# A change to a kernel

A Trainium2 kernel in raw Bass. Each change is traced through the code before it is run; then its result is given, and at the end why.

## The inputs

From the reference program:

~~~python
kernel_name = 'mk_gnn_preln_d2_gnn_r64_96c50f'
~~~

The reference program's inputs, by name, type and shape:

~~~text
x: float32 [50000, 128]
src: int32 [12500]
dst: int32 [12500]
edge_attr_128: float32 [12500, 128]
edge_weight1: float32 [12500, 1]
L0_gnn_W_in: float32 [128, 128]
L0_gnn_b_in: float32 [128]
L0_gnn_Wq: float32 [2, 128, 128]
L0_gnn_bq: float32 [2, 128]
L0_gnn_Wk: float32 [2, 128, 128]
L0_gnn_bk: float32 [2, 128]
L0_gnn_Wv: float32 [2, 128, 128]
L0_gnn_bv: float32 [2, 128]
L0_gnn_We: float32 [2, 1, 128]
L0_gnn_Wskip: float32 [2, 128, 128]
L0_gnn_bskip: float32 [2, 128]
L0_gnn_Wbeta: float32 [2, 384, 1]
L0_gnn_bn_gamma: float32 [2, 128]
L0_gnn_bn_beta: float32 [2, 128]
L1_gnn_u: float32 [64, 128]
L1_gnn_W1a: float32 [256, 256]
L1_gnn_b1a: float32 [256]
L1_gnn_W1b: float32 [256, 128]
L1_gnn_b1b: float32 [128]
L1_gnn_W2a: float32 [384, 256]
L1_gnn_b2a: float32 [256]
L1_gnn_W2b: float32 [256, 128]
L1_gnn_b2b: float32 [128]
~~~

## The kernel

This version passes the check below. Parts that the changes do not touch are left out, as marked.

~~~python
from collections import namedtuple
from contextlib import ExitStack, contextmanager
import concourse.bass as bass
from concourse import mybir
ALU = mybir.AluOpType
ACT = mybir.ActivationFunctionType
F32 = mybir.dt.float32
I32 = mybir.dt.int32
NODES, EDGES, D, HEADS, LAYERS = 50000, 12500, 128, 4, 2
HD = D // HEADS
TILE, TILES = 125, 4
CH = TILE * TILES
NCHUNK, ECHUNK = NODES // CH, EDGES // CH
# ... lines 14 to 22 left out
def made(k):
    return k + AHEAD + 1
def pipeline(eng, n, unroll, stages, peel=0):
    head = max(lag for lag, _ in stages) + peel
    turns = (n - head) // unroll
    def peeled(t):
        for lag, stage in stages:
            if 0 <= t - lag < n:
                stage(t - lag, (t - lag) % unroll, (t - lag) // unroll)
    for t in range(head):
        peeled(t)
    with eng.Fori(0, turns) as i:
        for s in range(unroll):
            for lag, stage in stages:
                d = head + s - lag
                stage(unroll * i + d, d % unroll, i + d // unroll)
    for t in range(head + unroll * turns, n + head - peel):
        peeled(t)
# ... lines 41 to 46 left out
def phase(nc, name, also=()):
# ... lines 48 to 56 left out
    with ExitStack() as ctx:
        yield Group(
            sb=lambda n, s, d=F32: ctx.enter_context(nc.sbuf_tensor(f"{name}_{n}", s, d)),
            ps=lambda n, s=(128, 512): ctx.enter_context(nc.psum_tensor(f"{name}_{n}", list(s), F32)),
            stage=lambda n: sem(n, AHEAD),
            count=lambda n: sem(n),
            loaded=lambda n, u: [sem(f"{n}{s}") for s in range(u)],
            stored=lambda n, u: [sem(f"{n}{s}", 16) for s in range(u)],
# ... lines 65 to 68 left out
def hold(sp, seen, sem, value):
    sp.wait_ge(sem, value)
    sp.sem_inc(seen, 1)
def rows_of(table, row0):
    return table[bass.ds(row0, CH), :].rearrange("(p j) f -> p (j f)", j=TILES)
def cols_of(table, col0, n=CH):
    return table[:, bass.ds(col0, n)]
# ... lines 76 to 84 left out
def flat(buf, q):
    return buf[:, q].rearrange("p j f -> p (j f)")
def tile_cols(t, j, ordered):
    return t[:, j:CH:TILES] if ordered else t[:, j * TILE:(j + 1) * TILE]
def by_tile(ps):
    return ps[:, 0:CH].rearrange("f (j p) -> f j p", j=TILES)
def in_order(t, ordered):
    return t.rearrange("f (p j) -> f j p", j=TILES) if ordered else t.rearrange("f (j p) -> f j p", j=TILES)
def prepare(nc, a, w, scratch, early):
    with phase(nc, "prep") as ph, nc.Block() as block:
        loaded, ones_made, pool_made = ph.count("loaded"), ph.count("ones_made"), ph.count("pool_made")
# ... lines 96 to 112 left out
        def _(sp):
            def load(dst, src):
# ... lines 115 to 136 left out
        def _(act):
            def load(dst, src):
# ... lines 139 to 208 left out
        def _(pe):
            pe.wait_ge(loaded, all_loaded)
            pe.wait_ge(ones_made, 8)
            for l in range(LAYERS):
                last = pe.transpose(ps[:, l * D:(l + 1) * D], w.Wskip[:, l], w.ident[:])
# ... lines 214 to 218 left out
            for h in range(2):
                last = pe.matmul(psg[:, 300 + h:301 + h], w2u[:, h * 128:(h + 1) * 128], ucol[:], start=True, stop=True)
            last.then_inc(pe_made, 1)
def norm_stats(dve, x, st, stats_made):
    for j in range(x.shape[1]):
        last = dve.bn_stats(st[:, j], x[:, j])
    last.then_inc(stats_made, 1)
def norm_aggr(dve, st, mv, stats_seen, aggr_made):
    dve.sem_inc(stats_seen, 1)
    for j in range(st.shape[1]):
        last = dve.bn_aggr(mv[:, j], st[:, j])
# ... lines 230 to 232 left out
def norm_relu(act, xn, x, rstd, nb, sem):
    for j in range(x.shape[1]):
        last = act.activation(xn[:, j], x[:, j], ACT.Relu, bias=nb[:, j:j + 1], scale=rstd[:, j:j + 1])
    last.then_inc(sem, 1)
def to_T(pe, ps, rows, ident, sem):
    for j in range(TILES):
        last = pe.transpose(ps[:, j * TILE:(j + 1) * TILE], rows[:, j], ident[0:TILE, 0:TILE])
    last.then_inc(sem, 1)
def to_rows(pe, ps, t, ident, ordered, sem):
    for j in range(TILES):
        last = pe.transpose(ps[0:TILE, j * D:(j + 1) * D], tile_cols(t, j, ordered), ident[:])
    last.then_inc(sem, 1)
def first_layer_in(nc, a, w, scratch, early, edge):
    U, X, DST, SRC, BY_ACT = 6, 18, 4, 5, (0, 2)
    chunks = NCHUNK + 2 * ECHUNK
    rounds = chunks // U
    with phase(nc, "first", (early.written, early.flagged)) as ph:
        index = ph.sb("index", [TILE, 2, 2, TILES], I32)
        x = ph.sb("x", [TILE, X, TILES, D])
        xn = ph.sb("xn", [TILE, 2, TILES, D])
        st = ph.sb("st", [TILE, 2, TILES, 6])
        mv = ph.sb("mv", [TILE, 2, U * TILES, 2])
        rstd, nb = (ph.sb(n, [TILE, 2, U * TILES]) for n in ("rstd", "nb"))
        ve, half_bits, guess_bits = ph.sb("ve", [TILE, U * TILES]), ph.sb("half_bits", [TILE, U * TILES], I32), ph.sb("guess_bits", [TILE, U * TILES], I32)
        root, part = ph.sb("root", [TILE, 2, U * TILES]), ph.sb("part", [TILE, 2, U * TILES])
        h0, sig = ph.sb("h0", [128, 2, CH]), ph.sb("sig", [128, 2, CH])
        h1, y = ph.sb("h1", [128, DST, CH]), ph.sb("y", [128, SRC, CH])
        cont, ywn = ph.sb("cont", [128, 2, CH]), ph.sb("ywn", [128, CH])
        psT, psW, psX, psZ = ([ph.ps(f"{n}{s}") for s in range(2)] for n in ("psT", "psW", "psX", "psZ"))
        x_loaded = ph.loaded("x_loaded", X)
# ... lines 263 to 286 left out
        with nc.Block() as block:
            @block.sync
            def _(sp):
                ph.start(sp)
                def load(k):
# ... lines 292 to 332 left out
            def _(pool):
                def fetch(k):
# ... lines 335 to 337 left out
                    end, half = (q - 2) // 2, q % 2
# ... lines 339 to 349 left out
            def _(dve):
# ... lines 351 to 356 left out
                def stats(k):
# ... lines 358 to 360 left out
                def aggr(k):
# ... lines 362 to 371 left out
                def newton(i):
                    def step(k):
                        if k % U != U - 1:
                            return
                        s = k // U % 2
                        guess = root[:, i - 1] if i else guess_bits[:].bitcast(F32)
                        after(dve.tensor_tensor(part[:, 0], ve[:], guess, ALU.mult))
                        after(dve.scalar_tensor_tensor(out=part[:, 1], in0=part[:, 0], scalar=-0.5, in1=guess, op0=ALU.mult, op1=ALU.mult))
                        if i == 2:
                            dve.wait_ge(m.xn, made(k - 2 * U))
                        after(dve.scalar_tensor_tensor(out=rstd[:, s] if i == 2 else root[:, i], in0=part[:, 1], scalar=1.5, in1=guess,
                                                       op0=ALU.add, op1=ALU.mult))
                        if i == 2:
                            dve.scalar_tensor_tensor(out=nb[:, s], in0=mv[:, s, :, 0], scalar=-1.0, in1=rstd[:, s],
                                                     op0=ALU.mult, op1=ALU.mult).then_inc(m.nb, 1)
# ... lines 387 to 407 left out
                def ystats(k):
# ... lines 409 to 424 left out
            def _(pe):
                def turn(k):
# ... lines 427 to 443 left out
            def _(act):
                def make_xn(k):
# ... lines 446 to 508 left out
def dense_second(nc, a, w, scratch, edge):
    U = 8
    with phase(nc, "second") as ph:
# ... lines 512 to 516 left out
        sig = ph.sb("sig", [128, 2, CH])
# ... lines 518 to 535 left out
        def edges(stage, unit=4):
            def step(k, q, r):
                if k % unit == 0:
                    c = k // unit
                    stage(c, c % 2, c // 2)
            return step
        with nc.Block() as block:
            @block.sync
            def _(sp):
                ph.start(sp)
                sp.dma_start(src[:], a["src"].rearrange("(p t) -> p t", t=NCHUNK)).then_inc(src_loaded, 16)
                def load(t, q, r):
# ... lines 548 to 614 left out
            def _(dve):
# ... lines 616 to 633 left out
                def ystats(k, q, r):
                    dve.wait_ge(m.y, made(k))
                    dve.bn_stats(w.ystats[:, k * 6:k * 6 + 6], y[:, k % 6]).then_inc(m.ystats, 1)
                def spread(c, s, r):
# ... lines 638 to 662 left out
            def _(pe):
                def turn(k, q, r):
# ... lines 665 to 680 left out
def dense_last(nc, a, w, scratch, out):
    U = 8
    with phase(nc, "last") as ph:
# ... lines 684 to 689 left out
        xn = ph.sb("xn", [TILE, 2, TILES, D])
# ... lines 691 to 693 left out
        rstd = ph.sb("rstd", [TILE, 4, TILES])
        nb = ph.sb("nb", [TILE, 4, TILES])
        g = ph.sb("g", [128, 2, CH])
        hid = ph.sb("hid", [128, 4, 2, CH])
        o = ph.sb("o", [TILE, U, TILES, D])
        psR = [ph.ps(f"psR{s}") for s in range(2)]
        psT, psE = ph.ps("psT"), ph.ps("psE")
        psH = [ph.ps(f"psH{h}") for h in range(2)]
        psO = [ph.ps(f"psO{s}") for s in range(2)]
        y_loaded, x_loaded = ph.loaded("y_loaded", 4), ph.loaded("x_loaded", 4)
# ... lines 704 to 712 left out
        def edges(stage, unit=4):
            def step(k, q, r):
                if q % unit == 0:
                    stage(2 * r + q // unit, q // unit, r)
            return step
        with nc.Block() as block:
            @block.sync
            def _(sp):
                ph.start(sp)
                def load(t, q, r):
# ... lines 723 to 752 left out
            def _(act):
# ... lines 754 to 757 left out
                def make_xn(k, q, r):
                    act.wait_ge(m.nb, made(k))
                    act.wait_ge(m.xT, made(k - 2))
                    norm_relu(act, xn[:, q % 2], x1[:, q], rstd[:, q % 4], nb[:, q % 4], m.xn)
                def make_g(k, q, r):
                    act.wait_ge(m.xT, made(k))
                    act.wait_ge(m.hidden, made(k - 2))
                    act.activation(g[:, q % 2], psT[:, 0:CH], ACT.Identity).then_inc(m.g, 1)
                def make_hid0(k, q, r):
                    act.wait_ge(m.hidden, made(k))
                    act.wait_ge(m.o_ps, made(k - 4))
                    act.activation(hid[:, q % 4, 0], psH[0][:, 0:CH], ACT.Relu, bias=w.b2u[:, 0:1]).then_inc(m.hid0, 1)
                def edges_bn(c, s, r):
                    act.wait_ge(e_loaded[s], 48 * r + 48)
                    act.wait_ge(e.h3, made(c - 2))
                    act.activation(eact[:, s], eyn[:, s], ACT.Relu, bias=w.bn[:, 1:2], scale=w.bn_neg[:]).then_inc(e.bn, 1)
                pipeline(act, NCHUNK, U, [(9, make_hid0), (7, make_g), (5, make_xn), (0, bn), (3, edges(edges_bn))])
            @block.gpsimd
            def _(pool):
                def add_h2(k, q, r):
                    pool.wait_ge(x_loaded[q // 2], 64 * r + 64)
                    pool.wait_ge(m.x1, made(k - 4))
                    pool.tensor_tensor(xh[:, q % 4], xin[:, q], hin[:, q], ALU.add).then_inc(m.xh, 1)
                def make_rstd(k, q, r):
                    pool.wait_ge(m.aggr, made(k))
                    pool.wait_ge(m.xn, made(k - 4))
                    pool.tensor_tensor(ve[:, q % 4], mv[:, q % 4, :, 1], w.eps[0:TILE, 0:TILES], ALU.add).then_inc(m.eps, 1)
                    pool.wait_ge(m.eps, made(k))
                    pool.tensor_tensor(rstd[:, q % 4], ve[:, q % 4], w.power[0:TILE, 0:TILES], ALU.pow).then_inc(m.rstd, 1)
                def add_bias(k, q, r):
# ... lines 788 to 792 left out
            def _(dve):
                def make_x1(k, q, r):
# ... lines 795 to 799 left out
                    dve.tensor_tensor(flat(x1, q), psR[q % 2][0:TILE], flat(xh, q % 4), ALU.add).then_inc(m.x1, 1)
                def stats(k, q, r):
                    dve.wait_ge(m.x1, made(k))
                    dve.wait_ge(m.aggr, made(k - 4))
                    norm_stats(dve, x1[:, q], st[:, q % 4], m.stats)
                def aggr(k, q, r):
                    dve.wait_ge(m.stats, made(k))
                    dve.wait_ge(m.xn, made(k - 4))
                    norm_aggr(dve, st[:, q % 4], mv[:, q % 4], m.seen, m.aggr)
                def bias(k, q, r):
                    dve.wait_ge(m.rstd, made(k))
                    dve.wait_ge(m.xn, made(k - 4))
                    norm_bias(dve, nb[:, q % 4], mv[:, q % 4], rstd[:, q % 4], m.nb)
                def make_hid1(k, q, r):
                    dve.wait_ge(m.hidden, made(k))
                    dve.wait_ge(m.o_ps, made(k - 4))
                    dve.tensor_scalar(hid[:, q % 4, 1], psH[1][:, 0:CH], w.b2u[:, 1:2], 0.0, ALU.add, ALU.max).then_inc(m.hid1, 1)
                def make_o(k, q, r):
# ... lines 818 to 821 left out
                    dve.tensor_tensor(flat(o, q), psO[q % 2][0:TILE], flat(x1b, q), ALU.add).then_inc(m.o, 1)
# ... lines 823 to 826 left out
                def edges_rows(c, s, r):
                    dve.wait_ge(e.turned, made(c))
                    dve.wait_ge(e_stored[s], 32 * r + 16)
                    dve.tensor_tensor(flat(erows, s), psE[0:TILE], flat(exd, s), ALU.add).then_inc(e.rows, 1)
                pipeline(dve, NCHUNK, U, [(4, edges(edges_h3)), (6, edges(edges_rows)), (9, make_hid1), (4, bias), (2, make_x1), (11, make_o), (2, stats), (2, aggr)])
            @block.tensor
            def _(pe):
                def turn(k, q, r):
                    pe.wait_ge(m.bn, made(k))
                    pe.wait_ge(m.x1, made(k - 2))
                    to_rows(pe, psR[q % 2], act1[:, q % 2], w.ident, False, m.turned)
                def turn_back(k, q, r):
                    pe.wait_ge(m.xn, made(k))
                    pe.wait_ge(m.g, made(k - 1))
                    to_T(pe, psT, xn[:, q % 2], w.ident, m.xT)
                def hidden(k, q, r):
                    pe.wait_ge(m.g, made(k))
                    pe.wait_ge(m.hid0, made(k - 1))
                    pe.wait_ge(m.hid1, made(k - 1))
                    for h in range(2):
                        last = pe.matmul(psH[h][:, 0:CH], w.W2a[:, 0, h * 128:(h + 1) * 128], g[:, q % 2], start=True, stop=True)
                    last.then_inc(m.hidden, 1)
                def output(k, q, r):
                    pe.wait_ge(m.hid0, made(k))
                    pe.wait_ge(m.hid1, made(k))
                    pe.wait_ge(m.o, made(k - 2))
                    for j in range(TILES):
                        for h in range(2):
                            last = pe.matmul(psO[q % 2][0:TILE, j * D:(j + 1) * D], tile_cols(hid[:, q % 4, h], j, False), w.W2b[:, h],
                                             start=(h == 0), stop=(h == 1))
                    last.then_inc(m.o_ps, 1)
                def turn_edges(c, s, r):
                    pe.wait_ge(e.h3, made(c))
                    pe.wait_ge(e.rows, made(c - 1))
                    to_rows(pe, psE, eh3[:, s], w.ident, True, e.turned)
# ... lines 862 to 867 stand in the diff
    pool.sem_inc(seen, 1)
    for j in range(TILES):
        pool.indirect_dma_start(rows[:, j], None, table, bass.IndirectOffsetOnAxis(index[:, j:j + 1], 0),
                                bounds_check=table.shape[0] - 1, oob_is_err=False).then_inc(sem, 16)
def scatter_ends(pool, seen, table, rows, index, sem):
    pool.sem_inc(seen, 1)
    for j in range(TILES):
        pool.indirect_dma_start(table, bass.IndirectOffsetOnAxis(index[:, j:j + 1], 0), rows[:, j], None,
                                bounds_check=table.shape[0] - 1, oob_is_err=False).then_inc(sem, 16)
def steps(n, stages):
    for t in range(min(0, min(lag for lag, _ in stages)), n + max(lag for lag, _ in stages)):
        for lag, stage in stages:
            if 0 <= t - lag < n:
                stage(t - lag)
def weight_row(a, k):
    return a["edge_weight1"][k * CH:(k + 1) * CH, :].rearrange("e o -> o e")
def compact_flags(scratch):
    t = scratch.ct[0:1, 0:CH + 1]
    return bass.AP(t.tensor, t.offset, [[CH, ECHUNK], [1, CH + 1]])
# ... lines 887 to 890 left out
def attention(nc, a, w, scratch, l, edge):
    U, C = 4, ECHUNK
    with phase(nc, f"att{l}") as ph:
        hd, hs = edge.hd, edge.hs
        ew = ph.sb("ew", [1, U, CH])
        qs, prod = ph.sb("qs", [128, 2, CH]), ph.sb("prod", [128, 2, CH])
        sel = ph.sb("sel", [128, C, 128])
# ... lines 898 to 901 left out
        fwd, bwd, run, ex, wt = (ph.sb(n, [128, CH]) for n in ("fwd", "bwd", "run", "ex", "wt"))
# ... lines 903 to 905 left out
        vs, pv = qs, prod
        ewb = run_cont[:, :, 0:CH]
        o, sig, dx = (ph.sb(n, [128, 2, CH]) for n in ("o", "sig", "dx"))
        yd = edge.hs
        kj = dx
        bank = [ph.ps(f"bank{i}") for i in range(8)]
        psQ, psK, psS, psT = bank[0:2], bank[2:4], bank[4], bank[5]
        psV, psB = bank[0:2], bank[2:4]
        psX, psZ = [bank[4], bank[6]], [bank[5], bank[7]]
        ew_loaded, ewb_loaded, cont_loaded = (ph.loaded(n, U) for n in ("ew_loaded", "ewb_loaded", "cont_loaded"))
        win_loaded, made_first = ph.count("win_loaded"), ph.count("made_first")
        idx = ph.sb("idx", [TILE, C, TILES], I32)
        idx_loaded, moved = ph.loaded("idx_loaded", U), ph.loaded("moved", U)
        if l == 0:
# ... lines 920 to 927 stand in the diff
        LAST = C - 1
        with nc.Block() as block:
            @block.sync
            def _(sp):
                ph.start(sp)
                sp.wait_ge(made_first, 1)
                for h in range(HEADS):
                    sp.dma_start(cont[32 * h:32 * h + C], compact_flags(scratch)).then_inc(win_loaded, 16)
                def load_index(k):
                    q = k % U
                    if k >= U:
                        hold(sp, ph.seen, idx_loaded[q], 16 * (k // U))
                    sp.dma_start(idx[:, k], index_slot(scratch.src_row if l else scratch.end_index, k * CH)).then_inc(idx_loaded[q], 16)
                def store_hd(k):
                    sp.dma_start(cols_of(scratch.hdT, k * CH), hd[:, k]).then_inc(hd_stored, 16)
                def load_weights_wide(k):
                    q = k % U
                    hold(sp, ph.seen, m.kj, made(k - U))
                    sp.dma_start(ewb[:, q], weight_row(a, k).to_broadcast([128, CH])).then_inc(ewb_loaded[q], 16)
                def load_weight(k):
                    q = k % U
                    hold(sp, ph.seen, m.v, made(k - U))
                    sp.dma_start(ew[:, q], weight_row(a, k)).then_inc(ew_loaded[q], 16)
                def load_cont(k):
                    q = k % U
                    hold(sp, ph.seen, m.yn, made(k - U))
                    if k < U:
                        hold(sp, ph.seen, m.kj, made(LAST))
                    sp.dma_start(run_cont[:, q], cont_window(scratch, k * CH)).then_inc(cont_loaded[q], 16)
                def store_yd(k):
                    hold(sp, ph.seen, m.yn, made(k))
                    sp.dma_start(cols_of(scratch.ydT, k * CH), yd[:, k]).then_inc(yd_stored, 16)
                steps(C, [(0, load_index), (0, load_weights_wide)] + [(0, store_hd)] * l)
                if l == 1:
                    sp.wait_ge(counted, 1)
                    sp.dma_start(scratch.rcnt.rearrange("o (c e) -> (o c) e", e=CH), bwd[0:C]).then_inc(rcnt_stored, 16)
                steps(C, [(0, load_weight), (0, load_cont)] + [(4, store_yd)] * l)
# ... lines 965 to 970 stand in the diff
            def _(pe):
                def turn(k):
                    pe.wait_ge(moved[k % U], 16 * TILES * (k // U + 1))
                    pe.wait_ge(m.hs, made(k - 1))
                    to_T(pe, psT, rows[:, k % U], w.ident, m.xT)
                def query_key(k):
                    s = k % 2
                    if l == 1:
                        pe.wait_ge(m.hs, made(k))
                    pe.wait_ge(m.qs, made(k - 2))
# ... lines 981 to 986 stand in the diff
                def value(k):
                    if k < 2:
                        pe.wait_ge(m.kj, made(LAST))
                        pe.wait_ge(m.qs, made(LAST))
                    pe.wait_ge(ew_loaded[k % U], 16 * (k // U + 1))
                    pe.wait_ge(m.vs, made(k - 2))
                    pe.matmul(psV[k % 2][:, 0:CH], w.Wv[:, l], hs[:, k], start=True, stop=False)
                    pe.matmul(psV[k % 2][:, 0:CH], w.We[:, l], ew[:, k % U], start=False, stop=True).then_inc(m.v, 1)
                def spread(k):
                    pe.wait_ge(m.weight, made(0))
                    pe.wait_ge(m.pv, made(k - 2))
                    pe.matmul(psB[k % 2][:, 0:CH], sel[:, k], wt[:], start=True, stop=True).then_inc(m.spread, 1)
                def skip(k):
                    pe.wait_ge(m.dx, made(k - 2))
                    pe.wait_ge(m.sig, made(k - 2))
                    pe.matmul(psX[k % 2][:, 0:CH], w.Wskip[:, l], hd[:, k], start=True, stop=True)
                    pe.matmul(psZ[k % 2][:, 0:CH], w.gate_h[:, l], hd[:, k], start=True, stop=False).then_inc(m.xz, 1)
# ... lines 1004 to 1010 stand in the diff
                pool.memset(cont[:], 0.0).then_inc(made_first, 1)
                if l == 0:
                    pool.iota(er[:], [[CH, C], [1, TILES], [0, MAPW]], base=NODES, channel_multiplier=TILES).then_inc(made_first, 1)
                    pool.wait_ge(made_first, 2)
                def fetch(k):
                    q = k % U
                    pool.wait_ge(idx_loaded[q], 16 * (k // U) + 16)
                    pool.wait_ge(m.xT, made(k - U))
                    gather(pool, ph.seen, rows[:, q], scratch.h2, idx[:, k], moved[q])
                def scatter(k):
                    q = k % U
                    pool.wait_ge(idx_loaded[q], 16 * (k // U) + 16)
                    scatter_ends(pool, ph.seen, scratch.node_map, er[:, k], idx[:, k], moved[q])
                steps(C, [(0, fetch if l else scatter)])
            @block.scalar
            def _(act):
                def source(k):
                    act.wait_ge(m.xT, made(k))
                    act.activation(by_edge(hs[:, k]), by_tile(psT), ACT.Identity).then_inc(m.hs, 1)
                def query(k):
# ... lines 1031 to 1036 stand in the diff
                    act.activation(vs[:, k % 2], psV[k % 2][:, 0:CH], ACT.Identity, bias=w.bv[:, l:l + 1]).then_inc(m.vs, 1)
                def gate(k):
# ... lines 1039 to 1045 stand in the diff
            @block.vector
            def _(dve):
                n = 0
                def after(ins):
                    nonlocal n
                    n += 1
                    ins.then_inc(compact, 1)
                    dve.wait_ge(compact, n)
                def product(k):
                    s = k % 2
                    dve.wait_ge(ewb_loaded[k % U], 16 * (k // U + 1))
                    dve.wait_ge(m.qk, made(k))
                    dve.scalar_tensor_tensor(out=kj[:, s], in0=ewb[:, k % U], scalar=w.We_col[:, l:l + 1], in1=psK[s][:, 0:CH],
                                             op0=ALU.mult, op1=ALU.add).then_inc(m.kj, 1)
                    dve.wait_ge(m.kj, made(k))
                    dve.wait_ge(m.qs, made(k))
                    dve.wait_ge(m.score, made(k - 2))
                    dve.scalar_tensor_tensor(out=prod[:, s], in0=kj[:, s], scalar=w.bk[:, l:l + 1], in1=qs[:, s],
                                             op0=ALU.add, op1=ALU.mult).then_inc(m.prod, 1)
# ... lines 1065 to 1074 left out
                def prepare(k):
# ... lines 1076 to 1095 left out
                    elif k == 8:
                        dve.tensor_scalar(near_mask[:], near[:], -1.0, BIG, ALU.add, ALU.mult)
                        dve.tensor_scalar(through_mask[:], through[:], -1.0, BIG, ALU.add, ALU.mult)
                        for z, none in ((zmax, -BIG), (zsum, 0.0)):
                            dve.memset(z[:, 0, 31:32], none)
                            last = dve.memset(z[:, 1, 0:1], none)
                        after(last)
                    elif k == 9:
                        after(dve.tensor_tensor(ind[:], w.ident[:, 0:32], w.ident[:, 32:64], ALU.add))
# ... lines 1105 to 1121 left out
                steps(C, [(0, product), (0, prepare)] + [(0, count)] * l)
                score = psS[:, 0:CH]
                dve.wait_ge(m.score, made(LAST))
                if l == 1:
                    dve.wait_ge(rcnt_stored, 16)
                after(dve.tensor_tensor_scan(fwd[:], apart[:, 0:CH], score, -BIG, ALU.add, ALU.max))
# ... lines 1128 to 1132 left out
                dve.tensor_tensor(run[:], score, run[:], ALU.subtract).then_inc(shifted, 1)
# ... lines 1134 to 1142 left out
                dve.tensor_tensor(wt[:], ex[:], bwd[:], ALU.mult).then_inc(m.weight, 1)
                def weigh(k):
                    s = k % 2
                    dve.wait_ge(m.spread, made(k))
                    dve.wait_ge(m.vs, made(k))
                    dve.tensor_tensor(pv[:, s], psB[s][:, 0:CH], vs[:, s], ALU.mult).then_inc(m.pv, 1)
                def total(k):
                    s, q = k % 2, k % U
                    dve.wait_ge(cont_loaded[q], 16 * (k // U + 1))
                    dve.wait_ge(m.gated, made(k - 2))
                    dve.wait_ge(m.pv, made(k))
                    dve.wait_ge(m.o, made(k - 1))
                    dve.tensor_tensor_scan(o[:, s], run_cont[:, q, 0:CH], pv[:, s], o[:, 1 - s, CH - 1:CH] if k else 0.0,
                                           ALU.mult, ALU.add).then_inc(m.o, 1)
                def combine(k):
                    s, q = k % 2, k % U
                    dve.wait_ge(m.xz, made(k))
                    dve.wait_ge(m.o, made(k))
                    dve.scalar_tensor_tensor(out=dx[:, s], in0=psX[s][:, 0:CH], scalar=w.bskip[:, l:l + 1], in1=o[:, s],
                                             op0=ALU.add, op1=ALU.subtract).then_inc(m.dx, 1)
                    dve.wait_ge(m.sig, made(k))
                    dve.wait_ge(m.dx, made(k))
                    dve.tensor_tensor(dx[:, s], sig[:, s], dx[:, s], ALU.mult).then_inc(m.gx, 1)
                    dve.wait_ge(m.gx, made(k))
                    dve.tensor_tensor(dx[:, s], dx[:, s], o[:, s], ALU.add).then_inc(m.y, 1)
                    dve.wait_ge(m.y, made(k))
# ... lines 1169 to 1174 stand in the diff
    N2 = 2 * TILES
    with phase(nc, "elast") as ph:
# ... lines 1177 to 1192 stand in the diff
        psT = [ph.ps(f"psT{s}") for s in range(2)]
# ... lines 1194 to 1203 stand in the diff
        with nc.Block() as block:
            @block.sync
            def _(sp):
                ph.start(sp)
                def load(k, q, r):
                    hold(sp, ph.seen, m.stats, made(k - U))
                    sp.dma_start(si[:, q], index_slot(scratch.src_row, k * CH)).then_inc(idx_loaded[q], 16)
                    hold(sp, ph.seen, m.xb, made(k - U))
# ... lines 1212 to 1219 stand in the diff
                    sp.dma_start(rcnt[:, q], run_row(scratch.rcnt, k * CH)).then_inc(run_loaded[q], 16)
                def load_ends(k, q, r):
# ... lines 1222 to 1228 stand in the diff
                    pool.wait_ge(idx_loaded[q], 16 * r + 16)
                    pool.wait_ge(m.xn, made(k - U))
                    gather(pool, ph.seen, x[:, q, TILES:N2], scratch.x1, si[:, q], moved[q])
                def place(k, q, r):
# ... lines 1233 to 1239 stand in the diff
            def _(dve):
                dve.memset(tot[:, 1, CH - 1:CH], 0.0).then_inc(m.init, 1)
                dve.wait_ge(m.init, made(0))
                def stats(k, q, r):
                    dve.wait_ge(moved[q], per * r + per)
                    dve.wait_ge(x_loaded[q], 16 * r + 16)
                    dve.wait_ge(m.aggr, made(k - U))
                    norm_stats(dve, x[:, q], st[:, q], m.stats)
                def aggr(k, q, r):
                    dve.wait_ge(m.stats, made(k))
                    dve.wait_ge(m.xn, made(k - U))
                    norm_aggr(dve, st[:, q], mv[:, q], m.aggr_seen, m.aggr)
                def bias(k, q, r):
                    dve.wait_ge(m.sd, made(k))
                    dve.wait_ge(m.xn, made(k - U))
# ... lines 1255 to 1264 stand in the diff
                    dve.tensor_tensor(xb[:, q], x[:, q, 0:TILES], w.b2b[:].rearrange("p (o f) -> p o f", o=1).to_broadcast([TILE, TILES, D]), ALU.add).then_inc(m.xb, 1)
                def total(k, q, r):
                    s = q % 2
                    dve.wait_ge(m.msg, made(k))
                    dve.wait_ge(m.tot, made(k - 1))
                    dve.wait_ge(run_loaded[q], 32 * r + 32)
# ... lines 1271 to 1277 stand in the diff
                    dve.tensor_scalar(hid2[:, q % 2, 1], psG[1][:, 0:CH], w.b2u[:, 1:2], 0.0, ALU.add, ALU.max).then_inc(m.hid21, 1)
                def output(k, q, r):
                    dve.wait_ge(m.o_ps, made(k))
                    dve.wait_ge(m.xb, made(k))
# ... lines 1282 to 1293 stand in the diff
                    last.then_inc(m.xT, 1)
                def message(k, q, r):
                    pe.wait_ge(m.hid0, made(k))
                    pe.wait_ge(m.hid1, made(k))
                    pe.wait_ge(m.msg, made(k - 1))
                    pe.matmul(psM[:, 0:CH], w.W1b[:, 0], hid[:, q % 2, 0], start=True, stop=False)
                    pe.matmul(psM[:, 0:CH], w.W1b[:, 1], hid[:, q % 2, 1], start=False, stop=True).then_inc(m.psm, 1)
                def output(k, q, r):
                    pe.wait_ge(m.hid20, made(k))
                    pe.wait_ge(m.hid21, made(k))
# ... lines 1304 to 1325 stand in the diff
                    pe.wait_ge(m.hid20, made(k - 1))
                    pe.wait_ge(m.hid21, made(k - 1))
                    for h in range(2):
# ... lines 1329 to 1335 stand in the diff
                    act.wait_ge(m.aggr, made(k))
                    act.wait_ge(m.xn, made(k - U))
                    act.activation(sd[:, q], mv[:, q, :, 1], ACT.Sqrt, bias=w.eps[0:TILE, 0:1]).then_inc(m.sd, 1)
                def make_xn(k, q, r):
                    act.wait_ge(m.nb, made(k))
                    act.wait_ge(m.xT, made(k - 2))
                    norm_relu(act, xn[:, q % 2], x[:, q], rstd[:, q], nb[:, q], m.xn)
# ... lines 1343 to 1367 stand in the diff
        ct=dram("ct", (1, EDGES + 1)), rcnt=dram("rcnt", (1, EDGES)), end_index=dram("end_index", (EDGES,), I32),
        node_map=dram("node_map", (NODES, MAPW), I32),
        src_row=dram("src_row", (EDGES,), I32),
        hT=dram("hT", (128, NODES)), yT=dram("yT", (128, NODES)),
# ... lines 1372 to 1378 stand in the diff
        w = Group(
            W_in=sb("W_in", [128, D]), Wq=sb("Wq", [128, L, D]), Wk=sb("Wk", [128, L, D]), Wv=sb("Wv", [128, L, D]),
            Wskip=sb("Wskip", [128, L, D]), We=sb("We", [1, L, D]), We_col=sb("We_col", [128, L]), gate_h=sb("gate_h", [128, L, D]),
            gate_out=sb("gate_out", [128, L, D]), heads=sb("heads", [128, D + 32]), blocks=sb("blocks", [128, D]), ident=sb("ident", [128, 128]),
            W1a=sb("W1a", [128, 2, 256]), W1b=sb("W1b", [128, 2, D]), W2a=sb("W2a", [128, 2, 256]),
            W2b=sb("W2b", [128, 2, D]), b_in=sb("b_in", [128, 1]), bq=sb("bq", [128, L]), bk=sb("bk", [128, L]),
            bv=sb("bv", [128, L]), bskip=sb("bskip", [128, L]), gamma=sb("gamma", [128, L]), beta=sb("beta", [128, L]),
            gate_b=sb("gate_b", [128, L]), gate_bh=sb("gate_bh", [128, L]), b1a=sb("b1a", [128, 2]),
            b1b=sb("b1b", [128, 1]), b2u=sb("b2u", [128, 2]), b2b=sb("b2b", [TILE, D]),
            power=sb("power", [128, 2 * TILES]), eps=sb("eps", [128, 2 * TILES]), two=sb("two", [128, 1]),
            ystats=sb("ystats", [128, 6 * NCHUNK]), ends=sb("ends", [128, 6 * ECHUNK]), wends=sb("wends", [128, 6 * ECHUNK]),
            bn=sb("bn", [128, 2]), bn_neg=sb("bn_neg", [128, 1]))
        with ExitStack() as resident:
            kept = lambda n, s, d=F32: resident.enter_context(nc.sbuf_tensor(n, s, d))
            edge = Group(hd=kept("hd", [128, ECHUNK, CH]), hs=kept("hs", [128, ECHUNK, CH]))
            map_words = edge.hd[0:TILE, MAP0:ECHUNK].rearrange("p c e -> p (c e)")[:, 0:NODES // TILE * MAPW].bitcast(I32)
            with ExitStack() as opening:
                opened = lambda n, s, d: opening.enter_context(nc.sbuf_tensor(n, s, d))
                early = Group(cont=opened("flags", [ECHUNK, CH + 1], F32), endi=opened("endi", [ECHUNK, CH], I32),
# ... lines 1398 to 1408 left out
_INS = ['x', 'src', 'dst', 'edge_attr_128', 'edge_weight1', 'L0_gnn_W_in', 'L0_gnn_b_in', 'L0_gnn_Wq', 'L0_gnn_bq',
# ... lines 1410 to 1426 left out
~~~

## The check

Each version is built for the chip and then run in the instruction-level simulator with its race detector on. The run must end, and the outputs must be finite and agree with the reference within bounds. A version can fail by a data race, a semaphore race, a deadlock, NaN or inf, wrong values, a read of memory that it has not written, or a refusal by the build. The simulator fills memory that was never written with NaN and refuses most reads of bytes that still belong to an earlier tile. The race detector takes semaphore waits and drains, with what follows from them, as order. Queue order serves between TensorE's matmuls and transposes, except in the row-tile case below; on another engine it does not order a compute instruction's write after an earlier compute instruction's read, whatever the distance. It also counts as data races, when nothing orders them, two engines on one PSUM bank and 32-partition quadrant, reads included; two matmuls from different row tiles of one tiling mode into one bank and quadrant; and two Pool instructions in which different Q7 cores both read or both write the same 16 partitions, the cores being counted from each operand's start partition. A wait on an engine's compute instruction covers its earlier compute instructions. Most reads of SBUF or PSUM bytes last written under another tensor's name are refused, padding included.

## Change 1, to the kernel above

~~~diff
--- before.py
+++ after.py
@@ -862,6 +862,10 @@
                 pipeline(pe, NCHUNK, U, [(5, edges(turn_edges)), (1, turn), (8, hidden), (6, turn_back), (10, output)])
 def by_edge(t):
     return t.rearrange("f (p j) -> f j p", j=TILES)
+def by_row(t):
+    return t.rearrange("f (p j) -> f p j", j=TILES)
+def from_edge(t):
+    return t.rearrange("f (j p) -> f p j", j=TILES)
 def index_slot(table, e0):
     return table[bass.ds(e0, CH)].rearrange("(p j) -> p j", j=TILES)
 def gather(pool, seen, rows, table, index, sem):
@@ -920,8 +924,12 @@
             er = ph.sb("er", [TILE, C, TILES, MAPW], I32)
         else:
             rows = ph.sb("rows", [TILE, U, TILES, D])
+            eT, eh = wt, (o, sig)
+            ea = ph.sb("ea", [TILE, 2, TILES, D])
+            ea_loaded, eh_stored = ph.loaded("ea_loaded", 2), ph.stored("eh_stored", 2)
+            psA, psP = bank[6], bank[7]
         hd_stored, yd_stored = ph.count("hd_stored"), ph.count("yd_stored")
-        names = "xT hs qk qs kj prod score weight spread v vs pv o xz gated sig dx gx y yn ystats"
+        names = "eaT eT eh0 eh1 attr0 attr1 xT hs qk qs kj prod score weight spread v vs pv o xz gated sig dx gx y yn ystats"
         m = Group(**{n: ph.stage(n + "_made") for n in names.split()})
         compact, shifted, exps_made = (ph.count(n) for n in ("compact_step", "shifted", "exps_made"))
         counted, rcnt_stored = ph.count("counted"), ph.count("rcnt_stored")
@@ -965,6 +973,8 @@
                 for q in range(U):
                     sp.wait_ge(moved[q], 16 * TILES * len(range(q, C, U)))
                 if l == 1:
+                    for s in range(2):
+                        sp.wait_ge(eh_stored[s], 16 + 32 * len(range(s, C, 2)))
                     sp.wait_ge(hd_stored, 16 * C)
                     sp.wait_ge(yd_stored, 16 * C)
             @block.tensor
@@ -981,6 +991,16 @@
                     pe.wait_ge(m.kj, made(k - 2))
                     pe.matmul(psQ[s][:, 0:CH], w.Wq[:, l], hd[:, k], start=True, stop=True)
                     pe.matmul(psK[s][:, 0:CH], w.Wk[:, l], hs[:, k], start=True, stop=True).then_inc(m.qk, 1)
+                def turn_attr(k):
+                    pe.wait_ge(ea_loaded[k % 2], 16 * (k // 2 + 1))
+                    pe.wait_ge(m.eT, made(k - 1))
+                    to_T(pe, psA, ea[:, k % 2], w.ident, m.eaT)
+                def attr_part(h):
+                    def step(k):
+                        pe.wait_ge(m.eT, made(k))
+                        pe.wait_ge(m.eh1 if h == 0 else m.eh0, made(k - 1 + h))
+                        pe.matmul(psP[:, 0:CH], w.W1a[:, 1, h * 128:(h + 1) * 128], eT[:], start=True, stop=True).then_inc(m.attr1 if h else m.attr0, 1)
+                    return step
                 def score(k):
                     pe.wait_ge(m.prod, made(k))
                     pe.matmul(psS[:, 0:CH], w.heads[:, 31 - k:159 - k], prod[:, k % 2], start=(k == 0), stop=(k == LAST)).then_inc(m.score, 1)
@@ -1004,7 +1024,10 @@
                 def gate(k):
                     pe.wait_ge(m.o, made(k))
                     pe.matmul(psZ[k % 2][:, 0:CH], w.gate_out[:, l], o[:, k % 2], start=False, stop=True).then_inc(m.gated, 1)
-                steps(C, [(0, turn)] * l + [(l, query_key), (l + 1, score)])
+                if l == 1:
+                    steps(C, [(0, turn), (0, turn_attr), (1, attr_part(0)), (1, query_key), (1, attr_part(1)), (2, score)])
+                else:
+                    steps(C, [(0, query_key), (1, score)])
                 steps(C, [(0, value), (0, spread), (1, skip), (1, gate)])
             @block.gpsimd
             def _(pool):
@@ -1031,6 +1054,23 @@
                     act.wait_ge(m.qk, made(k))
                     act.wait_ge(m.prod, made(k - 2))
                     act.activation(qs[:, k % 2], psQ[k % 2][:, 0:CH], ACT.Identity, bias=w.bq[:, l:l + 1]).then_inc(m.qs, 1)
+                def attr_T(k):
+                    act.wait_ge(m.eaT, made(k))
+                    act.wait_ge(m.attr1, made(k - 1))
+                    act.activation(eT[:], psA[:, 0:CH], ACT.Identity).then_inc(m.eT, 1)
+                def load_attr(k):
+                    hold(act, ph.seen, m.eaT, made(k - 2))
+                    act.dma_start(flat(ea, k % 2), rows_of(a["edge_attr_128"], k * CH)).then_inc(ea_loaded[k % 2], 16)
+                def store_attr(k):
+                    hold(act, ph.seen, m.eh1, made(k))
+                    for h in range(2):
+                        act.dma_start(cols_of(scratch.ehT[h], k * CH), eh[h][:, k % 2]).then_inc(eh_stored[k % 2], 16)
+                def attr_out(h):
+                    def step(k):
+                        act.wait_ge(m.attr1 if h else m.attr0, made(k))
+                        act.wait_ge(eh_stored[k % 2], 32 * (k // 2) + 16)
+                        act.activation(eh[h][:, k % 2], psP[:, 0:CH], ACT.Identity, bias=w.b1a[:, h:h + 1]).then_inc(m.eh1 if h else m.eh0, 1)
+                    return step
                 def value(k):
                     act.wait_ge(m.v, made(k))
                     act.wait_ge(m.pv, made(k - 2))
@@ -1039,7 +1079,10 @@
                     act.wait_ge(m.gated, made(k))
                     act.wait_ge(m.gx, made(k - 2))
                     act.activation(sig[:, k % 2], psZ[k % 2][:, 0:CH], ACT.Sigmoid, bias=w.gate_b[:, l:l + 1]).then_inc(m.sig, 1)
-                steps(C, [(0, source)] * l + [(l, query)])
+                if l == 1:
+                    steps(C, [(0, source), (1, attr_out(0)), (1, query), (1, attr_out(1)), (1, store_attr), (0, attr_T), (-2, load_attr)])
+                else:
+                    steps(C, [(0, query)])
                 act.wait_ge(shifted, 1)
                 act.activation(ex[:], run[:], ACT.Exp).then_inc(exps_made, 1)
                 steps(C, [(0, value), (1, gate)])
@@ -1169,6 +1212,9 @@
                     dve.scalar_tensor_tensor(out=yd[:, k], in0=run_cont[:, q, 1:CH + 1], scalar=-1.0, in1=dx[:, s], op0=ALU.add, op1=ALU.mult).then_inc(m.yn, 1)
                     dve.wait_ge(m.yn, made(k))
                     dve.bn_stats(w.ends[:, k * 6:k * 6 + 6], yd[:, k]).then_inc(m.ystats, 1)
+                if l == 1:
+                    for s in range(2):
+                        dve.wait_ge(eh_stored[s], 16 + 32 * len(range(s, C, 2)))
                 steps(C, [(0, weigh), (0, total), (1, combine)])
 def edge_last(nc, a, w, scratch, out):
     U = 4
@@ -1177,16 +1223,15 @@
         si, ends = (ph.sb(n, [TILE, U, TILES], I32) for n in ("si", "ends"))
         x = ph.sb("x", [TILE, U, N2, D])
         xb = ph.sb("xb", [TILE, U, TILES, D])
-        ea = ph.sb("ea", [TILE, U, TILES, D])
+        eh = ph.sb("eh", [128, U, 2, CH])
         xn = ph.sb("xn", [TILE, 2, N2, D])
         st = ph.sb("st", [TILE, U, N2, 6])
         mv = ph.sb("mv", [TILE, U, N2, 2])
         sd = ph.sb("sd", [TILE, U, N2])
         rstd, nb = ph.sb("rstd", [TILE, U, N2]), ph.sb("nb", [TILE, U, N2])
         g = ph.sb("g", [128, U, 2, CH])
-        eT = ph.sb("eT", [128, 2, CH])
         cont, rcnt = ph.sb("cont", [128, U, CH]), ph.sb("rcnt", [128, U, CH])
-        hid, hid2 = ph.sb("hid", [128, 2, 2, CH]), ph.sb("hid2", [128, 2, 2, CH])
+        pre, hid, hid2 = ph.sb("pre", [128, 2, 2, CH]), ph.sb("hid", [128, 2, 2, CH]), ph.sb("hid2", [128, 2, 2, CH])
         msg, tot = (ph.sb(n, [128, 2, CH]) for n in ("msg", "tot"))
         mean = ph.sb("mean", [128, 2, CH])
         o = ph.sb("o", [TILE, U, TILES, D])
@@ -1194,10 +1239,10 @@
         psH = [ph.ps(f"psH{s}") for s in range(2)]
         psG = [ph.ps(f"psG{s}") for s in range(2)]
         psM, psO = ph.ps("psM"), ph.ps("psO")
-        idx_loaded, ends_loaded, x_loaded, ea_loaded, run_loaded = (
-            ph.loaded(n, U) for n in ("idx_loaded", "ends_loaded", "x_loaded", "ea_loaded", "run_loaded"))
+        idx_loaded, ends_loaded, x_loaded, eh_loaded, run_loaded = (
+            ph.loaded(n, U) for n in ("idx_loaded", "ends_loaded", "x_loaded", "eh_loaded", "run_loaded"))
         moved, placed = ph.loaded("moved", U), ph.loaded("placed", U)
-        names = ("xb stats aggr_seen aggr sd rstd nb xn xT g eaT eT hid0 hid1 hidden psm msg tot mean "
+        names = ("xb stats aggr_seen aggr sd rstd nb xn xT g pre0 pre1 hid0 hid1 hidden psm msg tot mean "
                  "hidden2 hid20 hid21 o_ps o init")
         m = Group(**{n: ph.stage(n + "_made") for n in names.split()})
         per = 16 * TILES
@@ -1212,8 +1257,9 @@
                     hold(sp, ph.seen, m.xn, made(k - U))
                     sp.dma_start(x[:, q, 0:TILES].rearrange("p j f -> p (j f)"), rows_of(scratch.x1, NODES + k * CH)).then_inc(x_loaded[q], 16)
                 def load_attr(k, q, r):
-                    hold(sp, ph.seen, m.eaT, made(k - U))
-                    sp.dma_start(flat(ea, q), rows_of(a["edge_attr_128"], k * CH)).then_inc(ea_loaded[q], 16)
+                    hold(sp, ph.seen, m.pre1, made(k - U))
+                    for h in range(2):
+                        sp.dma_start(eh[:, q, h], cols_of(scratch.ehT[h], k * CH)).then_inc(eh_loaded[q], 16)
                 def load_run(k, q, r):
                     hold(sp, ph.seen, m.mean, made(k - U))
                     sp.dma_start(cont[:, q], run_row(scratch.ct, k * CH)).then_inc(run_loaded[q], 16)
@@ -1222,7 +1268,7 @@
                     if not (isinstance(r, int) and r == 0):
                         hold(sp, ph.seen, placed[q], per * r)
                     sp.dma_start(ends[:, q], index_slot(scratch.end_index, k * CH)).then_inc(ends_loaded[q], 16)
-                pipeline(sp, ECHUNK, U, [(0, load), (1, load_attr), (2, load_run), (5, load_ends)], peel=U)
+                pipeline(sp, ECHUNK, U, [(0, load), (1, load_attr), (3, load_run), (6, load_ends)], peel=U)
             @block.gpsimd
             def _(pool):
                 def fetch(k, q, r):
@@ -1233,7 +1279,7 @@
                     pool.wait_ge(ends_loaded[q], 16 * r + 16)
                     pool.wait_ge(m.o, made(k))
                     scatter_ends(pool, ph.seen, out, o[:, q], ends[:, q], placed[q])
-                pipeline(pool, ECHUNK, U, [(0, fetch), (7, place)], peel=U)
+                pipeline(pool, ECHUNK, U, [(0, fetch), (8, place)], peel=U)
                 for q in range(U):
                     pool.wait_ge(placed[q], per * len(range(q, ECHUNK, U)))
             @block.vector
@@ -1255,10 +1301,13 @@
                     dve.reciprocal(rstd[:, q], sd[:, q]).then_inc(m.rstd, 1)
                     dve.wait_ge(m.rstd, made(k))
                     norm_bias(dve, nb[:, q], mv[:, q], rstd[:, q], m.nb)
-                def half(k, q, r):
+                def add_attr(k, q, r):
                     dve.wait_ge(m.hidden, made(k))
-                    dve.wait_ge(m.psm, made(k - 2))
-                    dve.tensor_scalar(hid[:, q % 2, 1], psH[1][:, 0:CH], w.b1a[:, 1:2], 0.0, ALU.add, ALU.max).then_inc(m.hid1, 1)
+                    dve.wait_ge(eh_loaded[q], 32 * r + 32)
+                    dve.wait_ge(m.hid0, made(k - 2))
+                    dve.tensor_tensor(pre[:, q % 2, 0], psH[0][:, 0:CH], eh[:, q, 0], ALU.add).then_inc(m.pre0, 1)
+                    dve.wait_ge(m.hid1, made(k - 2))
+                    dve.tensor_tensor(pre[:, q % 2, 1], psH[1][:, 0:CH], eh[:, q, 1], ALU.add).then_inc(m.pre1, 1)
                 def add_bias(k, q, r):
                     dve.wait_ge(x_loaded[q], 16 * r + 16)
                     dve.wait_ge(m.o, made(k - U))
@@ -1271,7 +1320,7 @@
                     dve.tensor_tensor_scan(tot[:, s], cont[:, q], msg[:, s], tot[:, 1 - s, CH - 1:CH], ALU.mult, ALU.add).then_inc(m.tot, 1)
                     dve.wait_ge(m.tot, made(k))
                     dve.wait_ge(m.hidden2, made(k - 2))
-                    dve.tensor_tensor(mean[:, s], tot[:, s], rcnt[:, q], ALU.mult).then_inc(m.mean, 1)
+                    dve.tensor_tensor(from_edge(mean[:, s]), by_row(tot[:, s]), by_row(rcnt[:, q]), ALU.mult).then_inc(m.mean, 1)
                 def half2(k, q, r):
                     dve.wait_ge(m.hidden2, made(k))
                     dve.wait_ge(m.o_ps, made(k - 2))
@@ -1282,12 +1331,12 @@
                     if not (isinstance(r, int) and r == 0):
                         dve.wait_ge(placed[q], per * r)
                     dve.tensor_tensor(flat(o, q), psO[0:TILE], flat(xb, q), ALU.add).then_inc(m.o, 1)
-                pipeline(dve, ECHUNK, U, [(2, bias), (0, stats), (0, aggr), (6, output), (3, add_bias), (4, total), (5, half2), (3, half)], peel=U)
+                pipeline(dve, ECHUNK, U, [(2, bias), (0, stats), (0, aggr), (7, output), (3, add_bias), (5, total), (6, half2), (3, add_attr)], peel=U)
             @block.tensor
             def _(pe):
                 def turn(k, q, r):
                     pe.wait_ge(m.xn, made(k))
-                    pe.wait_ge(m.eT, made(k - 1))
+                    pe.wait_ge(m.g, made(k - 1))
                     for j in range(TILES):
                         for s in range(2):
                             last = pe.transpose(psT[s][:, j * TILE:(j + 1) * TILE], xn[:, q % 2, s * TILES + j], w.ident[0:TILE, 0:TILE])
@@ -1304,22 +1353,15 @@
                     pe.wait_ge(m.o, made(k - 1))
                     for j in range(TILES):
                         for h in range(2):
-                            last = pe.matmul(psO[0:TILE, j * D:(j + 1) * D], tile_cols(hid2[:, q % 2, h], j, True), w.W2b[:, h],
+                            last = pe.matmul(psO[0:TILE, j * D:(j + 1) * D], tile_cols(hid2[:, q % 2, h], j, False), w.W2b[:, h],
                                              start=(h == 0), stop=(h == 1))
                     last.then_inc(m.o_ps, 1)
-                def turn_attr(k, q, r):
-                    pe.wait_ge(ea_loaded[q], 16 * r + 16)
+                def hidden(k, q, r):
                     pe.wait_ge(m.g, made(k))
-                    for j in range(TILES):
-                        last = pe.transpose(psT[0][:, j * TILE:(j + 1) * TILE], ea[:, q, j], w.ident[0:TILE, 0:TILE])
-                    last.then_inc(m.eaT, 1)
-                def hidden(k, q, r):
-                    pe.wait_ge(m.eT, made(k))
-                    pe.wait_ge(m.hid0, made(k - 1))
-                    pe.wait_ge(m.hid1, made(k - 1))
+                    pe.wait_ge(m.pre0, made(k - 1))
+                    pe.wait_ge(m.pre1, made(k - 1))
                     for h in range(2):
-                        pe.matmul(psH[h][:, 0:CH], w.W1a[:, 0, h * 128:(h + 1) * 128], g[:, q, 1], start=True, stop=False)
-                        last = pe.matmul(psH[h][:, 0:CH], w.W1a[:, 1, h * 128:(h + 1) * 128], eT[:, q % 2], start=False, stop=True)
+                        last = pe.matmul(psH[h][:, 0:CH], w.W1a[:, 0, h * 128:(h + 1) * 128], g[:, q, 1], start=True, stop=True)
                     last.then_inc(m.hidden, 1)
                 def hidden2(k, q, r):
                     pe.wait_ge(m.mean, made(k))
@@ -1329,7 +1371,7 @@
                         pe.matmul(psG[h][:, 0:CH], w.W2a[:, 0, h * 128:(h + 1) * 128], g[:, q, 0], start=True, stop=False)
                         last = pe.matmul(psG[h][:, 0:CH], w.W2a[:, 1, h * 128:(h + 1) * 128], mean[:, q % 2], start=False, stop=True)
                     last.then_inc(m.hidden2, 1)
-                pipeline(pe, ECHUNK, U, [(3, turn), (6, output), (4, message), (3, turn_attr), (5, hidden2), (3, hidden)])
+                pipeline(pe, ECHUNK, U, [(3, turn), (7, output), (5, message), (6, hidden2), (3, hidden)])
             @block.scalar
             def _(act):
                 def deviation(k, q, r):
@@ -1343,25 +1385,23 @@
                 def make_g(k, q, r):
                     act.wait_ge(m.xT, made(k))
                     act.wait_ge(m.hidden2, made(k - U))
-                    act.activation(by_edge(g[:, q, 0]), by_tile(psT[0]), ACT.Identity)
-                    act.activation(by_edge(g[:, q, 1]), by_tile(psT[1]), ACT.Identity).then_inc(m.g, 1)
+                    act.activation(g[:, q, 0], psT[0][:, 0:CH], ACT.Identity)
+                    act.activation(g[:, q, 1], psT[1][:, 0:CH], ACT.Identity).then_inc(m.g, 1)
                 def make_msg(k, q, r):
                     act.wait_ge(m.psm, made(k))
                     act.wait_ge(m.tot, made(k - 2))
-                    act.activation(msg[:, q % 2], psM[:, 0:CH], ACT.Identity, bias=w.b1b[:, 0:1]).then_inc(m.msg, 1)
-                def make_eT(k, q, r):
-                    act.wait_ge(m.eaT, made(k))
-                    act.wait_ge(m.hidden, made(k - 2))
-                    act.activation(by_edge(eT[:, q % 2]), by_tile(psT[0]), ACT.Identity).then_inc(m.eT, 1)
-                def half(k, q, r):
-                    act.wait_ge(m.hidden, made(k))
+                    act.activation(by_edge(msg[:, q % 2]), by_tile(psM), ACT.Identity, bias=w.b1b[:, 0:1]).then_inc(m.msg, 1)
+                def halves(k, q, r):
+                    act.wait_ge(m.pre0, made(k))
                     act.wait_ge(m.psm, made(k - 2))
-                    act.activation(hid[:, q % 2, 0], psH[0][:, 0:CH], ACT.Relu, bias=w.b1a[:, 0:1]).then_inc(m.hid0, 1)
+                    act.activation(hid[:, q % 2, 0], pre[:, q % 2, 0], ACT.Relu).then_inc(m.hid0, 1)
+                    act.wait_ge(m.pre1, made(k))
+                    act.activation(hid[:, q % 2, 1], pre[:, q % 2, 1], ACT.Relu).then_inc(m.hid1, 1)
                 def half2(k, q, r):
                     act.wait_ge(m.hidden2, made(k))
                     act.wait_ge(m.o_ps, made(k - 2))
                     act.activation(hid2[:, q % 2, 0], psG[0][:, 0:CH], ACT.Relu, bias=w.b2u[:, 0:1]).then_inc(m.hid20, 1)
-                pipeline(act, ECHUNK, U, [(3, make_g), (2, make_xn), (4, make_msg), (3, make_eT), (5, half2), (3, half), (1, deviation)])
+                pipeline(act, ECHUNK, U, [(3, make_g), (2, make_xn), (5, make_msg), (6, half2), (3, halves), (1, deviation)])
 def program(nc, a, out):
     dram = lambda n, s, d=F32: nc.dram_tensor(n, s, d, kind="Internal").ap()
     scratch = Group(
@@ -1372,7 +1412,7 @@
         h2=dram("h2_rows", (NODES + EDGES, D)), x1=dram("x1_rows", (NODES + EDGES, D)),
         xd=dram("xd_rows", (EDGES, D)), x1d=dram("x1d_rows", (EDGES, D)),
         hdT=dram("hdT", (128, EDGES)), ydT=dram("ydT", (128, EDGES)),
-        ywT=dram("ywT", (128, EDGES)))
+        ywT=dram("ywT", (128, EDGES)), ehT=[dram(f"ehT{h}", (128, EDGES)) for h in range(2)])
     with ExitStack() as ctx:
         sb = lambda n, s, d=F32: ctx.enter_context(nc.sbuf_tensor(n, s, d))
         L = LAYERS
~~~

### Trace

**Step 1. Hunks in order.**
- `by_row`, `from_edge`: two views of 500 columns.
- `attention`, l=1: `eT = wt`, `eh = (o, sig)`, new `ea` [125,2,4,128], semaphores `ea_loaded` (from 0) and `eh_stored` (from 16), `psA` = bank 6, `psP` = bank 7; six new stage names.
- SP tail: waits for `eh_stored`.
- PE: `turn_attr`, `attr_part(0/1)`, new step lists.
- ACT: `attr_T`, `load_attr`, `store_attr`, `attr_out`, new step lists.
- DVE: waits on `eh_stored` before `weigh`/`total`.
- `edge_last`: `eh` [128,4,2,500] and `pre` replace `ea` and `eT`. SP lags are 0,1,3,6, Pool 0,8, output 7, total and message 5, half2 and hidden2 6. Edge order moves to `msg`, tile order to `g`, `hid`, `mean`. Relu of both halves is now on ACT.
- `program`: two DRAM tables `ehT0`, `ehT1`.

**Step 2. First trips of attention, l=1.** ACT t=-2 and -1: `load_attr(0)`, `load_attr(1)`, whose holds `made(-2)` and `made(-1)` are at most the start value AHEAD. PE t=0: `turn(0)`, `turn_attr(0)`. ACT t=0: `source(0)`, `attr_T(0)`, then `load_attr(2)` on eaT(0).
PE t=1: `turn(1)` needs hs(0), `turn_attr(1)` needs eT(0); then `attr_part(0)(0)`, `query_key(0)`, and `attr_part(1)(0)`, which needs eh0(0). ACT t=1: `source(1)`, `attr_out(0)(0)` on attr0(0), `query(0)` on qk(0), `attr_out(1)(0)` on attr1(0). PE reaches each producer without waiting on a later ACT item.
At t=12, `attr_T(12)` needs attr1(11), issued by PE at the same t after `turn_attr(12)`, which needs only eT(11). At t=25, `attr_part(0)(24)`, `query_key(24)` and `attr_part(1)(24)` finish the list; PE t=26 keeps `score(24)`. No cycle appears.

**Step 3. Do the two users of `psP` collide?** `attr_part(0)(k)` waits `made(k - 1)` of eh1, so the previous reader is done. `attr_part(1)(k)` waits `made(k)` of eh0, because `k - 1 + h` is k. `psA` is rewritten only after `pe.wait_ge(m.eT, made(k - 1))`. The PSUM page calls for bank × quadrant guarding, and these waits give it. `start=True` clears bits only in its own bank, so the open score group in bank 4 is untouched.

**Step 4. Is the last reading of bank 7 ordered before `skip(1)` writes psZ[1], also bank 7?** The wait `m.qs, made(LAST)` in `value` does not suffice: `query(24)` stands before `attr_out(1)(24)` on ACT. However, `spread(0)` waits `m.weight`. The write of `wt` consumes `ex`, and ACT's Exp stands after `attr_out(1)(24)`. The DVE wait on `exps_made` lies in left-out lines, but the product `ex[:], bwd[:]` already needed it. `spread(0)` precedes `skip(1)` on PE, so the order holds for banks 6 and 7.

**Step 5. Reuse of `wt`, `o`, `sig`.** DVE writes `wt` after that Exp. ACT had by then waited attr1(24), which covers both PE readings of `eT`.
`o[:,0]` is written by `total(0)`, after DVE waits 16+32·13 = 432 and 16+32·12 = 400 on the two `eh_stored`, which are the final counts. `sig` is written by ACT `gate(0)`, after gated(0), after PE's wait on o(0), which is after the same DVE waits. Within the loop, `attr_out` for k=2 waits 48, the start value plus two stores; k=24 waits 400, twelve earlier pairs. `store_attr` waits eh1(k), which also covers eh0(k) on the same engine.
Lines of `prepare` and `count` are left out; the printed ones do not touch these three buffers or banks 6 and 7.

**Step 6. Semaphores of the new DMAs.** `load_attr(k)` waits eaT(k-2), and `turn_attr(k-2)` waited the full 16 of its slot, so no two loads share a count in flight. A pair of stores shares 32, and the next pair of that slot comes after its full count. `hold` on ACT increments `seen` as SP does. Plain copies from ACT are legal HWDGE.

**Step 7. Layout.** `rows_of` puts edge 4p+j at partition p, slot j. `to_T` puts it in column 125j+p, so `ehT` is in tile order. In `edge_last`, `g` copies `psT` straight, which is tile order too, so `psH + eh` agrees column by column.
`by_edge(msg)` from `by_tile(psM)` restores edge order before the scan with `cont`. `from_edge(mean)` at (p,j) is column 125j+p and `by_row(tot)` is 4p+j, so `mean` returns to tile order. `hid2` is therefore in tile order, and `tile_cols(..., False)` matches it. Bias `b1a` enters once, in `attr_out`; W1a part 1 is applied in `attr_part` and part 0 in `hidden`. Values agree.

**Step 8. Buffers of `edge_last`.** `pre` is rewritten after hid0(k-2) and hid1(k-2). `hid` is rewritten after psm(k-2), before both Relus. `psH` is rewritten after pre0 and pre1 of k-1. The removed wait on eT(k-1) in `turn` becomes `m.g, made(k - 1)`, and g's increment stands on the second copy, covering both `psT` banks.
`eh` slots are reloaded after pre1(k-4). `add_attr` waits 32r+32: 32 for k=0, 224 for k=24 (r=6), the sum of seven pairs. `g` slots wait hidden2(k-4), which follows hidden(k-4) on PE. `tot[s]` is rewritten after tot(k-1), which covers mean(k-2) before it on DVE. The DVE add has one PSUM and one SBUF input, which is legal.

**Step 9. Could the new lags deadlock?** At turn t, DVE does bias(t-2), stats(t), aggr(t), output(t-7), add_bias(t-3), total(t-5), half2(t-6), add_attr(t-3). `add_bias(t-3)` needs o(t-7), done just before. `total(t-5)` needs msg(t-5), from ACT at t, from PE message(t-5), from halves at t-2. PE hidden2(t-6) needs mean of DVE at t-1; hidden(t-3) needs g at t, which needs turn(t-3) at t.
ACT `halves(t-3)` needs add_attr(t-3) of DVE at t, which needs that hidden and nothing later on ACT. SP load_run(t-3) needs mean(t-7), from DVE at t-2; load_ends(t-6) needs place(t-10), Pool at t-2; place needs o(t-8), DVE at t-1. All edges point back.

**Step 10. Loops.** SP: head 10, three turns of 4 to t=21, peeled to 30. Output in the DVE loop starts at d = 11-7 = 4, so r is at least 1 and the `placed` branch is right. PE: head 11, three turns to t=22, lag 3 reaching k=19, then peeled to 31; every k to 24 is covered.

**Step 11. Space.** `att1` grows by 4096 bytes per partition for `ea`. Several tensors are left out, so the total cannot be formed. `edge_last` grows by 11808 bytes beside about 110 KB of its own printed tensors, and it takes no `edge` argument.

**Step 12. Weighing.** No fault follows from the printed lines. The riskiest new access is the double use of `o` and `sig` as store buffers, closed by `dve.wait_ge(eh_stored[s], 16 + 32 * len(range(s, C, 2)))`. What remains is unseen use of `wt`, `o` or `sig` in `count` or `prepare`, and SBUF space in `att1`. The forecast is a pass.

Verdict before the run: it passes the check (chance of passing: 85 in 100).

### Result

The version passed the check. It also gave the right result on a Trainium2 chip.

## Why change 1 passed

A near version failed with a data race:

~~~text
RaceCondition: Single-core race (core 0)
WRITE(att1_o) without proper synchronization with prior op READ(att1_o) that updates att1_eh_stored0 to 416, but this WRITE only waited on att1_eh_stored0 >= 400 since its last clear or decrement (644 increments before that are not counted). The prior op is SDMA packets on HWDGE queue of Activation (qActDynamicHW) engines 0,1,2,3,4,5,6,7,8,9,10,11,12,13,14,15 (#91 on engine 0).
[cut]
~~~

From that version to this one:

~~~diff
--- before.py
+++ after.py
@@ -1213,4 +1213,7 @@
                     dve.wait_ge(m.yn, made(k))
                     dve.bn_stats(w.ends[:, k * 6:k * 6 + 6], yd[:, k]).then_inc(m.ystats, 1)
+                if l == 1:
+                    for s in range(2):
+                        dve.wait_ge(eh_stored[s], 16 + 32 * len(range(s, C, 2)))
                 steps(C, [(0, weigh), (0, total), (1, combine)])
 def edge_last(nc, a, w, scratch, out):
~~~

The riskiest spot is the second use of `eh = (o, sig)`: ACT stores these buffers to `scratch.ehT` by DMA, and DVE then overwrites `o` in `total`. The rule comes from the DMA page: only the full completion count shows that a DMA has finished. `eh_stored[0]` starts at 16 and gains 32 for each of 13 even k, ending at 432. The last `attr_out(24)` waits 32·12+16 = 400, so the pair for k=24 lies beyond it: the `o` half brings 416, the `sig` half 432.

The near version lacked the two DVE waits. Its message fits exactly: the read of `att1_o` raises `att1_eh_stored0` to 416, while the write had only 400 behind it. That 400 likely reached DVE through ACT's `query(24)` and `m.qs`, and again through Exp and `exps_made`. The writer is not named; `total(0)`, the first write of `o[:,0]`, is likely.

Here `dve.wait_ge(eh_stored[s], 16 + 32 * len(range(s, C, 2)))` waits 432 and 400, the final counts of both slots. ACT's `gate(0)` writes `sig` only after `gated(0)`, which follows PE's wait on `o`, so the same line covers it. The SP waits at the phase's end come too late to order those writes.

The trace in hindsight. The forecast was right. Step 5 decided it: it found the final counts 432 and 400, set them against the 400 of k=24, and followed `sig` back to the same DVE waits.

Step 2 has one false phrase: `turn_attr(12)` "needs only eT(11)". It also waits `ea_loaded[0]` at 16·7 = 112; `load_attr(12)` needs eaT(10), so no cycle follows.

Step 4, and step 5 for `wt`, rested on the left-out DVE wait on `exps_made`. Step 5 could not see all of `prepare` and `count`, and step 11 could not total `att1`. The pass settles that the build found space and that the checker met no conflict there.

To carry over. When a buffer that DMAs store from is handed to later compute writes, check that the first writer waits for the final completion count, itself or through a chain of waits, since the loop's own reuse wait stops short of the last stores.
